# A change to a kernel

A Trainium2 kernel in raw Bass. Each change is traced through the code before it is run; then its result is given, and at the end why.

## The inputs

From the reference program:

~~~python
kernel_name = 'mk_flamingo_gated_d1_seqx_r4_957b65'
~~~

The reference program's inputs, by name, type and shape:

~~~text
x: float32 [4, 512, 512]
ctx_2048: float32 [4, 1601, 512]
g_xattn: float32 [1]
g_ffn: float32 [1]
L0_xattn_q_w: float32 [512, 512]
L0_xattn_q_b: float32 [512]
L0_xattn_k_w: float32 [512, 512]
L0_xattn_k_b: float32 [512]
L0_xattn_v_w: float32 [512, 512]
L0_xattn_v_b: float32 [512]
L0_xattn_k_img_w: float32 [512, 512]
L0_xattn_k_img_b: float32 [512]
L0_xattn_v_img_w: float32 [512, 512]
L0_xattn_v_img_b: float32 [512]
L0_xattn_o_w: float32 [512, 512]
L0_xattn_o_b: float32 [512]
L0_xattn_norm_q_w: float32 [512]
L0_xattn_norm_k_w: float32 [512]
L0_xattn_norm_k_img_w: float32 [512]
L0_ffn_w_gate: float32 [512, 8]
L0_ffn_w_gate_up: float32 [8, 512, 512]
L0_ffn_w_down: float32 [8, 256, 512]
L0_ffn_w_sh_gate_up: float32 [512, 2048]
L0_ffn_w_sh_down: float32 [1024, 512]
~~~

## The kernel

This version passes the check below.

~~~python
import numpy as np
from contextlib import ExitStack
import concourse.bass as bass
from concourse import mybir
F32 = mybir.dt.float32
F32R = mybir.dt.float32r
U32 = mybir.dt.uint32
ACT = mybir.ActivationFunctionType
ALU = mybir.AluOpType
AX = mybir.AxisListType
NB = 4
D = 512
LQ = 512
NTXT, NIMG = 1344, 257
NK = NTXT + NIMG
NKP = NK + 1
NKT = 13
SCALE = 1.0 / float(np.sqrt(np.float32(32.0)))
NE = 8
class Queue:
    def __init__(self, eng, sem):
        self.eng, self.sem, self.n, self.seen = eng, sem, 0, {}
    def wait(self, *handles):
        for h in handles:
            if h is not None and self.seen.get(h[0].name, 0) < h[1]:
                self.eng.wait_ge(*h)
                self.seen[h[0].name] = h[1]
    def do(self, fn, *waits, mark=True):
        self.wait(*waits)
        ins = fn(self.eng)
        if mark:
            ins.then_inc(self.sem, 1)
            self.n += 1
            return (self.sem, self.n)
        return None
    def dma(self, slot, fn, *waits):
        self.wait(*waits)
        fn(self.eng).then_inc(slot.sem, 16)
        slot.n += 16
        return (slot.sem, slot.n)
class Slot:
    def __init__(self, sem):
        self.sem, self.n = sem, 0
class Banks:
    def __init__(self, banks):
        self.banks, self.at, self.readers = banks, 0, [[] for _ in banks]
    def take(self):
        i = self.at % len(self.banks)
        self.at += 1
        r, self.readers[i] = self.readers[i], []
        return self.banks[i], i, r
    def read_by(self, i, handle):
        self.readers[i].append(handle)
def flamingo_program(nc, ap):
    ctx = ExitStack()
    with ctx:
        def sem(name):
            return ctx.enter_context(nc.semaphore(name))
        PE, DVE, ACTQ, POOL, SP = (Queue(e, sem(n)) for e, n in (
            (nc.tensor, "c_pe"), (nc.vector, "c_dve"), (nc.scalar, "c_act"), (nc.gpsimd, "c_pool"), (nc.sync, "c_sp")))
        slots = []
        def slot(name):
            slots.append(Slot(sem(name)))
            return slots[-1]
        def sb(stack, name, shape, dt):
            return stack.enter_context(nc.sbuf_tensor(name, shape, dt))
        ps = ctx.enter_context(nc.psum_tensor("ps", [128, 8, 512], F32))
        KHd = nc.dram_tensor("KHd", (NB, D, NKP), F32).ap()
        KLd = nc.dram_tensor("KLd", (NB, D, NKP), F32).ap()
        Vd = nc.dram_tensor("Vd", (NB, NK, D), F32).ap()
        QHd = nc.dram_tensor("QHd", (NB, D, LQ), F32).ap()
        QLd = nc.dram_tensor("QLd", (NB, D, LQ), F32).ap()
        def barrier():
            h = [(q.sem, q.n) for q in (PE, DVE, ACTQ, POOL) if q.n] + [(s.sem, s.n) for s in slots if s.n]
            for q in (PE, DVE, ACTQ, POOL, SP):
                q.wait(*h)
        def three(out, ah, al, bh, bl, first, last, *waits):
            PE.do(lambda e: e.matmul(out, ah, bh, start=first, stop=False), *waits, mark=False)
            PE.do(lambda e: e.matmul(out, ah, bl, start=False, stop=False), mark=False)
            return PE.do(lambda e: e.matmul(out, al, bh, start=False, stop=last), mark=last)
        ident = sb(ctx, "ident", [128, 128], F32)
        acc = sb(ctx, "acc", [128, 16, D], F32)
        tg = sb(ctx, "tg", [128, 2], F32)
        gin = sb(ctx, "gin", [128, 2], F32)
        st3 = sb(ctx, "st3", [128, 16, 12], F32)
        h_st3 = {}
        s_c = slot("s_c")
        h_id = SP.dma(s_c, lambda e: e.dma_start(ident[:], ap["ident"]))
        SP.dma(s_c, lambda e: e.dma_start(gin[:, 0:1], ap["g_xattn"].partition_broadcast(128)))
        h_g = SP.dma(s_c, lambda e: e.dma_start(gin[:, 1:2], ap["g_ffn"].partition_broadcast(128)))
        h_id = h_g
        h_tg = ACTQ.do(lambda e: e.activation(tg[:], gin[:], ACT.Tanh), h_g)
        Kst = [sb(ctx, "Kst0", [128, 4, NKP], F32R)]
        Qst = [sb(ctx, "Qst0", [128, 4, LQ], F32R)]
        kflat = Kst[0][:].rearrange("p a b -> p (a b)")
        def in_kst0(at, k, n):
            return kflat[:, at:at + k * n].rearrange("p (k n) -> p k n", k=k)
        mp = sb(ctx, "mp", [128, 16, 4], F32)
        mx = sb(ctx, "mx", [128, 16, 2], F32)
        mn = sb(ctx, "mn", [128, 16, 4], F32R)
        mrow = sb(ctx, "mrow", [16, LQ], F32R)
        p1 = ExitStack()
        bias = sb(p1, "bias", [128, 8, D], F32)
        QB, QNW, KB, KNW, VB, KIB, KINW, VIB = range(8)
        Whs = sb(p1, "Whs", [128, 4, 4, D], F32R)
        Wls = sb(p1, "Wls", [128, 4, 4, D], F32R)
        WQ, WK, WV, WKI, WVI = range(5)
        Wh = [in_kst0(0, 4, D)] + [Whs[:, i] for i in range(4)]
        Wl = [in_kst0(2048, 4, D)] + [Wls[:, i] for i in range(4)]
        raw = sb(p1, "raw", [128, 2, 4, 256], F32)
        wraw = raw[:].rearrange("p a b c -> p (a b c)").rearrange("p (k o) -> p k o", k=4)
        ch = sb(p1, "ch", [128, 2, 4, 256], F32R)
        cl = sb(p1, "cl", [128, 2, 4, 256], F32R)
        kf = sb(p1, "kf", [128, 4, D], F32)
        lnst = sb(p1, "lnst", [128, 16, 4], F32)
        vf = sb(p1, "vf", [128, 2, D], F32)
        junk = sb(p1, "junk", [128, D], F32)
        sth = sb(p1, "sth", [128, 2, 4, 258], F32R)
        stl = sb(p1, "stl", [128, 2, 4, 258], F32R)
        xn = sb(p1, "xn", [128, 2, D], F32)
        st = sb(p1, "st", [128, 8, 8], F32)
        bst = sb(p1, "bst", [128, 4, 6], F32)
        s_ob, s_ind = slot("s_ob"), slot("s_ind")
        s_b, s_x, s_x0, s_w = slot("s_b"), slot("s_x"), slot("s_x0"), slot("s_w")
        s_raw = [slot(f"s_raw{i}") for i in range(2)]
        s_st = [slot(f"s_st{i}") for i in range(2)]
        s_v = [slot(f"s_v{i}") for i in range(2)]
        xv = ap["x"].rearrange("b (t p) d -> p (b t) d", p=128)
        h_x = [SP.dma(s_x0, lambda e: e.dma_start(acc[:, 0:4, :], xv[:, 0:4, :]))]
        wsplit, wfree = {}, None
        def fetch_w(name):
            return SP.dma(s_w, lambda e: e.dma_start(wraw, ap[name].rearrange("(k p) o -> p k o", p=128)), wfree)
        def split_w(w, h):
            nonlocal wfree
            hh = ACTQ.do(lambda e: e.activation(Wh[w], wraw, ACT.Copy), h)
            wfree = DVE.do(lambda e: e.tensor_sub(Wl[w], wraw, Wh[w].bitcast(F32)), h, hh)
            wsplit[w] = (hh, wfree)
        split_w(WQ, fetch_w("q_wT"))
        names = ["q_b", "norm_q_w", "k_b", "norm_k_w", "v_b", "k_img_b", "norm_k_img_w", "v_img_b"]
        for i, n in enumerate(names):
            h_bias = SP.dma(s_b, lambda e: e.dma_start(bias[:, i, :], ap[n].partition_broadcast(128)))
        h_x += [SP.dma(s_x, lambda e: e.dma_start(acc[:, 4:16, :], xv[:, 4:16, :]))] * 3
        later_w = [(WK, "k_wT"), (WV, "v_wT"), (WKI, "k_img_wT"), (WVI, "v_img_wT")]
        ra = Banks([0, 1])
        mm, tr = Banks(range(2, 6)), Banks(range(6, 8))
        nst = 0
        st_last = [None] * 8
        def rms_root(src, rows, row_wait):
            nonlocal nst
            r = nst % 8
            nst += 1
            a = ACTQ.do(lambda e: e.activation(junk[:rows], src, ACT.Square, accum_out=st[:rows, r, 0:1]),
                        row_wait, st_last[r], (ACTQ.sem, ACTQ.n))
            b_ = DVE.do(lambda e: e.tensor_scalar(st[:rows, r, 1:2], st[:rows, r, 0:1], 1.0 / D, 1e-6, ALU.mult, ALU.add), a)
            return r, ACTQ.do(lambda e: e.activation(st[:rows, r, 2:3], st[:rows, r, 1:2], ACT.Sqrt), b_)
        def rms_scale(src, rows, root, parts):
            r, c = root
            d = DVE.do(lambda e: e.reciprocal(st[:rows, r, 3:4], st[:rows, r, 2:3]), c)
            for p0, p1_, nw in parts:
                h = DVE.do(lambda e: e.scalar_tensor_tensor(src[p0:p1_], src[p0:p1_], st[p0:p1_, r, 3:4], bias[p0:p1_, nw, :], ALU.mult, ALU.mult), d)
            st_last[r] = h
            return h
        kf_free, vf_free = [None] * 4, [None] * 2
        st_free = [[] for _ in range(2)]
        nkf = nvf = 0
        def transposed(src, rows, src_wait, hi, lo, dst_waits, extra=False):
            bank, i, free = tr.take()
            for g in range(4):
                h = PE.do(lambda e, g=g: e.transpose(ps[:, bank, g * 128:g * 128 + rows], src[:, g * 128:g * 128 + 128], ident[:rows, :rows]),
                          src_wait, h_id, *free, mark=(g == 3))
            v = ps[:, bank, :].rearrange("p (g s) -> p g s", g=4)[:, :, 0:rows]
            a = ACTQ.do(lambda e: e.activation(hi, v, ACT.Copy), h, *dst_waits)
            d = DVE.do(lambda e: e.tensor_sub(lo, v, hi.bitcast(F32)), a, *dst_waits)
            tr.read_by(i, a)
            tr.read_by(i, d)
            return a, d, h
        xn_free = [None] * 2
        ch_free = [None] * 2
        q_pending = []
        q_done = []
        def finish_q(b, t, slot3, hnorm):
            s, c0 = (t // 2) % 2, 128 * (t % 2)
            a, d, ht = transposed(kf[:, slot3, :], 128, hnorm, sth[:, s, :, c0:c0 + 128], stl[:, s, :, c0:c0 + 128], st_free[s])
            kf_free[slot3] = ht
            q_done.extend([a, d])
            if t % 2:
                for src, dst in ((sth, QHd), (stl, QLd)):
                    st_free[s] = [SP.dma(s_st[s], lambda e, src=src, dst=dst: e.dma_start(
                        dst[b].rearrange("(k p) s -> p k s", p=128)[:, :, 256 * s:256 * s + 256], src[:, s, :, 0:256].bitcast(F32)), *q_done)]
                q_done.clear()
        h_ln = {}
        def ln_stats(b):
            for k in range(4 * b, 4 * b + 4):
                a = DVE.do(lambda e: e.bn_stats(bst[:, k % 4, :], acc[:, k, :]), h_x[b])
            for k in range(4 * b, 4 * b + 4):
                a = DVE.do(lambda e: e.bn_aggr(lnst[:, k, 0:2], bst[:, k % 4, :]), a)
            v = lnst[:, 4 * b:4 * b + 4, :]
            a = DVE.do(lambda e: e.tensor_scalar(v[:, :, 2], v[:, :, 1], 1e-5, None, ALU.add), a)
            c = ACTQ.do(lambda e: e.activation(v[:, :, 3], v[:, :, 2], ACT.Sqrt), a)
            h_ln[b] = DVE.do(lambda e: e.reciprocal(v[:, :, 2], v[:, :, 3]), c)
        h_xn, h_xT, roots, scaled, h_q1 = {}, {}, {}, {}, {}
        KF = {}
        for i in range(-2, 18):
            k = i + 2
            if k < 16:
                if k % 4 == 0:
                    ln_stats(k // 4)
                h_xn[k] = DVE.do(lambda e: e.tensor_scalar(xn[:, k % 2, :], acc[:, k, :], lnst[:, k, 0:1], lnst[:, k, 2:3], ALU.subtract, ALU.mult),
                                 h_ln[k // 4], xn_free[k % 2])
            k = i + 1
            if 0 <= k < 16:
                xs = k % 2
                a, d, ht = transposed(xn[:, xs, :], 128, h_xn[k], ch[:, xs, :, 0:128], cl[:, xs, :, 0:128], [ch_free[xs]])
                xn_free[xs] = ht
                h_xT[k] = (a, d)
            k = i
            if 0 <= k < 16:
                xs = k % 2
                bank, bi, free = mm.take()
                for kk in range(4):
                    hq = three(ps[:, bank, :], ch[:, xs, kk, 0:128], cl[:, xs, kk, 0:128], Wh[WQ][:, kk, :], Wl[WQ][:, kk, :],
                               kk == 0, kk == 3, *h_xT[k], *wsplit[WQ], *free)
                ch_free[xs] = hq
                s3 = KF[k] = nkf % 4
                nkf += 1
                h = DVE.do(lambda e: e.tensor_tensor(kf[:, s3, :], ps[:, bank, :], bias[:, QB, :], ALU.add), hq, h_bias, kf_free[s3])
                mm.read_by(bi, h)
                roots[k] = rms_root(kf[:, s3, :], 128, h)
            k = i - 1
            if 0 <= k < 16:
                scaled[k] = rms_scale(kf[:, KF[k], :], 128, roots[k], [(0, 128, QNW)])
            k = i - 2
            if 0 <= k < 16:
                finish_q(k // 4, k % 4, KF[k], scaled[k])
            if i >= 0 and i % 3 == 0 and later_w:
                w_on_way = (later_w[0][0], fetch_w(later_w.pop(0)[1]))
            if i > 0 and i % 3 == 2 and w_on_way:
                split_w(*w_on_way)
                w_on_way = None
        s_k2 = [[slot(f"s_k2{i}{j}") for j in range(2)] for i in range(2)]
        s_q2 = [slot(f"s_q2{i}") for i in range(2)]
        s_v2 = [slot(f"s_v2{i}") for i in range(2)]
        s_m2 = [slot(f"s_m2{i}") for i in range(2)]
        s_c2 = slot("s_c2")
        NG = 4 * NB
        kst_free = [[] for _ in range(2)]
        qst_free = [[] for _ in range(2)]
        vg_free = [[] for _ in range(2)]
        h_k, h_q, h_v = {}, {}, {}
        def load_group(G, *waits):
            b, g, s = G // 4, G % 4, G % 2
            rows = slice(128 * g, 128 * g + 128)
            def head_rows(d):
                return d[b, rows, :].rearrange("(j p) s -> p j s", p=32)
            def load_k(jp):
                for p0, d in ((0, KHd), (32, KHd), (64, KLd)):
                    h_k[G, jp] = SP.dma(s_k2[s][jp], lambda e: e.dma_start(
                        Kst[s][p0:p0 + 32, 2 * jp:2 * jp + 2, :].bitcast(F32), head_rows(d)[:, 2 * jp:2 * jp + 2, :]), *kst_free[s], *waits)
            load_k(0)
            for p0, d in ((0, QHd), (32, QLd), (64, QHd)):
                h_q[G] = SP.dma(s_q2[s], lambda e: e.dma_start(Qst[s][p0:p0 + 32].bitcast(F32), head_rows(d)), *qst_free[s], *waits)
            load_k(1)
        def load_values(G):
            b, g, s = G // 4, G % 4, G % 2
            rows = slice(128 * g, 128 * g + 128)
            SP.dma(s_v2[s], lambda e: e.dma_start(
                Vg[s][:, 0:12, :], Vd[b, 0:1536, rows].rearrange("(t p) d -> p t d", p=128)), *vg_free[s])
            h_v[G] = SP.dma(s_v2[s], lambda e: e.dma_start(Vg[s][0:65, 12, :], Vd[b, 1536:NK, rows]))
        CH = [(0, 512), (512, 1024), (1024, NTXT), (NTXT, NKP)]
        mdone = {}
        def max_units(G):
            s = G % 2
            last = {}
            units = []
            for j in range(4):
                for qt in range(4):
                    for c, (c0, c1) in enumerate(CH):
                        def unit(qt=qt, j=j, c=c, c0=c0, c1=c1):
                            bank, i, free = ra.take()
                            h = PE.do(lambda e: e.matmul(ps[:, bank, 0:c1 - c0], Qst[s][0:96, j, 128 * qt:128 * qt + 128],
                                                         Kst[s][0:96, j, c0:c1], start=True, stop=True), h_k[G, j // 2], h_q[G], *free)
                            h = DVE.do(lambda e: e.reduce_max(mp[:, 4 * qt + j, c:c + 1], ps[:, bank, 0:c1 - c0], AX.X), h, last.get("mpfree"))
                            ra.read_by(i, h)
                            last["h"] = h
                            last["pe"] = (PE.sem, PE.n)
                        units.append(unit)
            hs = []
            def negated():
                a = DVE.do(lambda e: e.tensor_reduce(mx[:, :, 0], mp[:, :, 0:3], axis=AX.X, op=ALU.max), last["h"], mdone.get(("mn", G - 1)))
                b_ = DVE.do(lambda e: e.tensor_copy(mx[:, :, 1], mp[:, :, 3]), last["h"])
                for k in range(2):
                    c = DVE.do(lambda e, k=k: e.tensor_scalar(mn[:, :, 2 * k], mx[:, :, k], -1.0, None, ALU.mult), a, b_)
                    hs.append(DVE.do(lambda e, k=k: e.scalar_tensor_tensor(mn[:, :, 2 * k + 1], mx[:, :, k], -1.0, mn[:, :, 2 * k].bitcast(F32), ALU.mult, ALU.subtract), c))
            def rows_of_m():
                bank, i, free = ra.take()
                for qt in range(4):
                    h = PE.do(lambda e, qt=qt: e.transpose(ps[0:16, bank, 128 * qt:128 * qt + 128],
                                                           mn[:, 4 * qt:4 * qt + 4, :].bitcast(F32), ident[:]), *hs, *free, mark=(qt == 3))
                mdone[("mn", G)] = h
                h = DVE.do(lambda e: e.tensor_copy(mrow[:], ps[0:16, bank, :]), h, mdone.get(("row", G - 1)))
                ra.read_by(i, h)
                for j in range(4):
                    mdone[G] = SP.dma(s_m2[s], lambda e, j=j: e.dma_start(Qst[s][96:100, j, :].bitcast(F32), mrow[4 * j:4 * j + 4, :].bitcast(F32)), h, *qst_free[s])
                mdone[("row", G)] = mdone[G]
            return units, negated, rows_of_m
        raw_free = [[wfree], [wfree]]
        ctf = ap["ctxT"]
        k_pending = []
        nchunk = 0
        def finish_k(b, c, j, rows, s, s3, hnorm, last, width):
            c0 = 128 * j
            a, d, ht = transposed(kf[:rows, s3, :], rows, hnorm, sth[:, s, :, c0:c0 + rows], stl[:, s, :, c0:c0 + rows], st_free[s])
            kf_free[s3] = ht
            k_done.extend([a, d])
            if c == 6:
                for q, dst in ((ACTQ, sth), (DVE, stl)):
                    if q is ACTQ:
                        k_done.append(q.do(lambda e, dst=dst: e.activation(dst[:, s, :, rows:rows + 1], dst[:, s, :, rows - 1:rows].bitcast(F32), ACT.Copy), a))
                    else:
                        k_done.append(q.do(lambda e, dst=dst: e.tensor_copy(dst[:, s, :, rows:rows + 1], dst[:, s, :, rows - 1:rows].bitcast(F32)), d))
            if last:
                for src, dst in ((sth, KHd), (stl, KLd)):
                    st_free[s] = [SP.dma(s_st[s], lambda e, src=src, dst=dst: e.dma_start(
                        dst[b].rearrange("(k p) s -> p k s", p=128)[:, :, 256 * c:256 * c + width],
                        src[:, s, :, 0:width].bitcast(F32)), *k_done)]
                k_done.clear()
        k_done = []
        h_indk, hx = [], scaled[15]
        xflat = xn[96:100].rearrange("p a b -> p (a b)")
        for c0, c1 in ((0, NKP // 2), (NKP // 2, NKP)):
            h = SP.dma(s_ind, lambda e: e.dma_start(xflat[:, 0:c1 - c0], ap["ind"][:, c0:c1]), hx, *xn_free)
            for j in range(4):
                hx = ACTQ.do(lambda e: e.activation(Kst[0][96:100, j, c0:c1], xflat[:, 0:c1 - c0], ACT.Copy), h, *wsplit[WQ], hq)
        h_indk.append(hx)
        units0, rows0_due = [], False
        chunks = [(b, c) for b in range(NB) for c in range(7)]
        h_raw, h_split = {}, {}
        def load_chunk(n):
            (b, c), s = chunks[n], n % 2
            w = 256 if c < 6 else 65
            h_raw[n] = SP.dma(s_raw[s], lambda e: e.dma_start(
                raw[:, s, :, 0:w], ctf[b].rearrange("(k p) s -> p k s", p=128)[:, :, 256 * c:256 * c + w]), *raw_free[s])
        def split_chunk(n):
            (b, c), s = chunks[n], n % 2
            w = 256 if c < 6 else 65
            hh = ACTQ.do(lambda e: e.activation(ch[:, s, :, 0:w], raw[:, s, :, 0:w], ACT.Copy), h_raw[n], ch_free[s])
            hl = POOL.do(lambda e: e.tensor_tensor(cl[:, s, :, 0:w], raw[:, s, :, 0:w], ch[:, s, :, 0:w].bitcast(F32), ALU.subtract), h_raw[n], hh, ch_free[s])
            raw_free[s] = [hh, hl]
            h_split[n] = (hh, hl)
        h_xb = []
        obb = bias[:, QB, :]
        h_ob = SP.dma(s_ob, lambda e: e.dma_start(obb, ap["o_b"].partition_broadcast(128)), scaled[15])
        load_chunk(0)
        load_chunk(1)
        split_chunk(0)
        for b in range(NB):
            for c in range(7):
                n = 256 if c < 6 else 65
                s = nchunk % 2
                if (b, c) == (1, 1):
                    load_group(0, *[(q.sem, q.n) for q in s_st])
                    units0, negated0, rows0 = max_units(0)
                hh, hl = h_split[nchunk]
                if nchunk + 1 < len(chunks):
                    split_chunk(nchunk + 1)
                if nchunk + 2 < len(chunks):
                    load_chunk(nchunk + 2)
                nchunk += 1
                for j in range(2 if c < 6 else 1):
                    rows = 128 if c < 6 else 65
                    t = 2 * c + j
                    if t < 10:
                        parts = [(0, 128, WK, WV, KB, KNW, VB)]
                    elif t == 10:
                        parts = [(0, 64, WK, WV, KB, KNW, VB), (64, 128, WKI, WVI, KIB, KINW, VIB)]
                    else:
                        parts = [(0, rows, WKI, WVI, KIB, KINW, VIB)]
                    s3 = nkf % 4
                    nkf += 1
                    hk = []
                    for p0, p1_, wk, wv, kb, knw, vb in parts:
                        bank, i, free = mm.take()
                        for kk in range(4):
                            hm = three(ps[:rows, bank, :], ch[:, s, kk, 128 * j:128 * j + rows], cl[:, s, kk, 128 * j:128 * j + rows],
                                       Wh[wk][:, kk, :], Wl[wk][:, kk, :], kk == 0, kk == 3, hh, hl, *wsplit[wk], *free)
                        h = DVE.do(lambda e, s3=s3, bank=bank, p0=p0, p1_=p1_, kb=kb: e.tensor_tensor(
                            kf[p0:p1_, s3, :], ps[p0:p1_, bank, :], bias[p0:p1_, kb, :], ALU.add), hm, kf_free[s3])
                        mm.read_by(i, h)
                        hk.append(h)
                    hn = rms_scale(kf[:rows, s3, :], rows, rms_root(kf[:rows, s3, :], rows, hk[-1]), [(p[0], p[1], p[5]) for p in parts])
                    if k_pending:
                        finish_k(*k_pending.pop())
                    sv = nvf % 2
                    nvf += 1
                    for p0, p1_, wk, wv, kb, knw, vb in parts:
                        bank, i, free = mm.take()
                        for kk in range(4):
                            hm = three(ps[:rows, bank, :], ch[:, s, kk, 128 * j:128 * j + rows], cl[:, s, kk, 128 * j:128 * j + rows],
                                       Wh[wv][:, kk, :], Wl[wv][:, kk, :], kk == 0, kk == 3, *wsplit[wv], *free)
                        h = DVE.do(lambda e, sv=sv, bank=bank, p0=p0, p1_=p1_, vb=vb: e.tensor_tensor(
                            vf[p0:p1_, sv, :], ps[p0:p1_, bank, :], bias[p0:p1_, vb, :], ALU.add), hm, vf_free[sv])
                        mm.read_by(i, h)
                    vf_free[sv] = SP.dma(s_v[sv], lambda e, b=b, t=t, rows=rows, sv=sv: e.dma_start(
                        Vd[b, 128 * t:128 * t + rows, :], vf[:rows, sv, :]), h)
                    ch_free[s] = hm
                    k_pending.append((b, c, j, rows, s, s3, hn, j == 1 or c == 6, n if c < 6 else 66))
                    if units0:
                        for _ in range(2):
                            units0.pop(0)()
                        if not units0:
                            negated0()
                            rows0_due = True
                    elif rows0_due:
                        rows0()
                        rows0_due = False
                    if t < 4:
                        k = 4 * b + t
                        h_xb.append(DVE.do(lambda e: e.scalar_tensor_tensor(acc[:, k, :], obb, tg[:, 0:1], acc[:, k, :], ALU.mult, ALU.add), h_ob, h_tg, *h_xn.values()))
        finish_k(*k_pending.pop())
        p1.close()
        barrier()
        p2 = ExitStack()
        Kst.append(sb(p2, "Kst1", [128, 4, NKP], F32R))
        Qst.append(sb(p2, "Qst1", [128, 4, LQ], F32R))
        Vg = [sb(p2, f"Vg{i}", [128, NKT, 128], F32) for i in range(2)]
        P = [sb(p2, f"P{i}", [128, 4, LQ], F32) for i in range(4)]
        sacc = sb(p2, "sacc", [128, 4, LQ], F32)
        aTh = sb(p2, "aTh", [128, 4, LQ], F32R)
        aTl = sb(p2, "aTl", [128, 4, LQ], F32R)
        Woh = sb(p2, "Woh", [128, 4, D], F32R)
        Wol = sb(p2, "Wol", [128, 4, D], F32R)
        woraw = P[1]
        rt = sb(p2, "rt", [128, D], F32)
        ot = sb(p2, "ot", [128, D], F32)
        oi = sb(p2, "oi", [128, D], F32)
        rr = sb(p2, "rr", [128, D], F32)
        pp = sb(p2, "pp", [128, D], F32)
        ones = sb(p2, "ones", [128, 32], F32)
        load_values(0)
        indf = P[0][96:100].rearrange("p a b -> p (a b)")[:, 0:NKP]
        SP.dma(s_c2, lambda e: e.dma_start(indf, ap["ind"]))
        h_wo = SP.dma(s_c2, lambda e: e.dma_start(woraw[:], ap["o_wT"].rearrange("(k p) o -> p k o", p=128)))
        h_ind = h_wo
        load_group(1)
        load_values(1)
        h_ones = DVE.do(lambda e: e.memset(ones[:], 1.0))
        for j in range(4):
            h = ACTQ.do(lambda e: e.activation(Kst[1][96:100, j, :], indf, ACT.Copy), h_ind)
        h_indk.append(h)
        a = ACTQ.do(lambda e: e.activation(Woh[:], woraw[:], ACT.Copy), h_wo)
        h_wos = DVE.do(lambda e: e.tensor_sub(Wol[:], woraw[:], Woh[:].bitcast(F32)), a)
        rb = Banks([2, 3, 4])
        ra.banks.append(5)
        ra.readers.append([])
        p_free = [[h_indk[1]], [h_wos], [], []]
        npt = 0
        o_free = []
        a_free = []
        ON_POOL = (0, 1, 2, 4, 5, 7, 8)
        shared = {"sacc": None, "ot": None, "o": [], "a": []}
        def project_tile(b, t, h6):
            k = 4 * b + t
            bank, i, free = ra.take()
            for kk in range(4):
                h = three(ps[:, bank, :], aTh[:, kk, 128 * t:128 * t + 128], aTl[:, kk, 128 * t:128 * t + 128],
                          Woh[:, kk, :], Wol[:, kk, :], kk == 0, kk == 3, *h6, h_wos, *free)
            d = DVE.do(lambda e: e.scalar_tensor_tensor(acc[:, k, :], ps[:, bank, :], tg[:, 0:1], acc[:, k, :], ALU.mult, ALU.add), h, h_xb[k])
            ra.read_by(i, d)
            d = DVE.do(lambda e: e.bn_stats(st3[:, k, 0:6], acc[:, k, :]), d)
            h_st3[k] = DVE.do(lambda e: e.bn_aggr(st3[:, k, 6:8], st3[:, k, 0:6]), d)
            shared["a"] = [h]
        def group(G):
            g, s = G % 4, G % 2
            pslot, hexp, at_end = {}, {}, {}
            h_sacc = [None]
            def scores(kt, j):
                m = 128 if kt < 12 else 65
                if j == 0:
                    pslot[kt], hexp[kt] = (NKT * G + kt) % 4, []
                pt = P[pslot[kt]]
                bank, i, free = rb.take()
                h = PE.do(lambda e: e.matmul(ps[:m, bank, :], Kst[s][0:100, j, 128 * kt:128 * kt + m], Qst[s][0:100, j, :],
                                             start=True, stop=True), h_k[G, j // 2], h_q[G], h_indk[s], mdone[G], *free)
                if kt == 12 and j == 3:
                    kst_free[s] = qst_free[s] = [h]
                h = ACTQ.do(lambda e: e.activation(pt[:m, j, :], ps[:m, bank, :], ACT.Exp, scale=SCALE), h, *p_free[pslot[kt]])
                rb.read_by(i, h)
                hexp[kt].append(h)
            def heads(bank, w, pt, p0, p1_, first, last, *waits):
                for j in range(4):
                    h = PE.do(lambda e: e.matmul(ps[32 * j:32 * j + 32, bank, :], w(j), pt[p0:p1_, j, :], start=first, stop=last,
                                                 tile_position=(p0, 32 * j)), *waits, *(shared["o"] if first else []), mark=(j == 3))
                return h
            def weigh(kt, p0, p1_, first, last):
                h = heads(6, lambda j: Vg[s][p0:p1_, kt, 32 * j:32 * j + 32], P[pslot[kt]], p0, p1_, first, last, h_v[G], *hexp[kt])
                p_free[pslot[kt]] = p_free_pool.pop((G, kt), []) + [h]
                return h
            def total(kt, p0, p1_, first, last):
                h = heads(7, lambda j: ones[p0:p1_, :], P[pslot[kt]], p0, p1_, first, last, h_ones, *hexp[kt])
                p_free[pslot[kt]] = [h]
                return h
            def add_on_pool(kt):
                i = ON_POOL.index(kt)
                if i == 0:
                    return
                x = P[pslot[ON_POOL[0]]] if i == 1 else sacc
                w = hexp[ON_POOL[0]] if i == 1 else [h_sacc[0]]
                h = h_sacc[0] = POOL.do(lambda e: e.tensor_tensor(sacc[:], x[:], P[pslot[kt]][:], ALU.add), *w, *hexp[kt], shared["sacc"])
                p_free_pool[G, kt] = [h]
                if i == 1:
                    p_free_pool[G, ON_POOL[0]] = [h]
            def pool_total():
                h = heads(7, lambda j: ones[:, :], sacc, 0, 128, False, True, h_sacc[0])
                shared["sacc"] = h
                h1 = ACTQ.do(lambda e: e.activation(ot[:], ps[:, 6, :], ACT.Copy), h, shared["ot"])
                h2 = ACTQ.do(lambda e: e.activation(rt[:], ps[:, 7, :], ACT.Copy), h, shared["ot"])
                shared["o"] = [h1, h2]
                at_end["txt"] = h2
            def end(h):
                h2 = at_end["txt"]
                h1 = DVE.do(lambda e: e.tensor_tensor(oi[:], ps[:, 6, :], rt[:], ALU.mult), h, h2, *shared.get("h6", []))
                h3 = DVE.do(lambda e: e.tensor_tensor(ot[:], ot[:], ps[:, 7, :], ALU.mult), h, h2)
                h4 = DVE.do(lambda e: e.tensor_tensor(pp[:], rt[:], ps[:, 7, :], ALU.mult), h, h2)
                shared["o"] = [h1, h3, h4]
                hr, out = [], []
                def inverse(c):
                    cs = slice(128 * c, 128 * c + 128)
                    hr.append(DVE.do(lambda e: e.reciprocal(rr[:, cs], pp[:, cs]), h4))
                def normalise():
                    hc = POOL.do(lambda e: e.tensor_tensor(oi[:], oi[:], ot[:], ALU.add), h1, h3)
                    hd = POOL.do(lambda e: e.tensor_tensor(oi[:], oi[:], rr[:], ALU.mult), hc, hr[-1])
                    shared["ot"] = hd
                    out.append(hd)
                def split():
                    he = ACTQ.do(lambda e: e.activation(aTh[:, g, :], oi[:], ACT.Copy), out[0], *shared["a"])
                    hf = POOL.do(lambda e: e.tensor_tensor(aTl[:, g, :], oi[:], aTh[:, g, :].bitcast(F32), ALU.subtract), he, *shared["a"])
                    shared["h6"] = [he, hf]
                later[2] += [lambda: inverse(0)]
                later[3] += [lambda: inverse(1)]
                later[4] += [lambda: inverse(2)]
                later[5] += [lambda: inverse(3), normalise]
                later[7] += [split]
                if g == 3:
                    for t in range(4):
                        later[8 + t // 2] += [lambda t=t: project_tile(G // 4, t, shared["h6"])]
            return scores, weigh, total, add_on_pool, pool_total, end
        later = [[] for _ in range(NKT)]
        p_free_pool = {}
        units = []
        for step in range(NKT * NG + 2):
            G, kt = divmod(step, NKT)
            def unit(n):
                for _ in range(n):
                    if units:
                        units.pop(0)()
                        if not units:
                            negated()
            if kt == 0 and G < NG:
                cur = group(G)
                if G + 1 < NG:
                    units, negated, rows = max_units(G + 1)
            n = 1 if kt >= 2 else 0
            if G < NG:
                scores = cur[0]
                for j in range(4):
                    scores(kt, j)
                    unit(n)
                if kt - 1 in ON_POOL:
                    cur[3](kt - 1)
                while later[kt]:
                    later[kt].pop(0)()
            if step >= 2:
                pG, pk = divmod(step - 2, NKT)
                if pk == 0:
                    past = cur
                _, weigh, total, add_on_pool, pool_total, end = past
                if pk < 10:
                    weigh(pk, 0, 128, pk == 0, False)
                    unit(n)
                    if pk not in ON_POOL:
                        total(pk, 0, 128, pk == 3, False)
                        unit(n)
                    unit(n if kt % 2 else 0)
                    if pk == 9:
                        weigh(10, 0, 64, False, True)
                        unit(2)
                        total(10, 0, 64, False, False)
                        unit(64)
                        pool_total()
                elif pk == 10:
                    weigh(10, 64, 128, True, False)
                    if pG + 1 < NG:
                        rows()
                    total(10, 64, 128, True, False)
                elif pk == 11:
                    weigh(11, 0, 128, False, False)
                    total(11, 0, 128, False, False)
                else:
                    weigh(12, 0, 65, False, True)
                    h = total(12, 0, 65, False, True)
                    vg_free[pG % 2] = [h]
                    end(h)
                    if pG + 2 < NG:
                        load_values(pG + 2)
            if kt == 12 and G + 2 < NG:
                load_group(G + 2)
        for x in later:
            while x:
                x.pop(0)()
        p2.close()
        barrier()
        p3 = ExitStack()
        xTh = sb(p3, "xTh", [128, 4, 2048], F32R)
        xTl = sb(p3, "xTl", [128, 4, 2048], F32R)
        gur = [sb(p3, f"gur{i}", [128, 4, 512], F32) for i in range(1)]
        dnr = [sb(p3, f"dnr{i}", [128, 2, 512], F32) for i in range(1)]
        guh = [in_kst0(0, 4, 512), sb(p3, "guh1", [128, 4, 512], F32R)]
        gul = [in_kst0(2048, 4, 512), sb(p3, "gul1", [128, 4, 512], F32R)]
        dnh = [in_kst0(4096, 2, 512), sb(p3, "dnh1", [128, 2, 512], F32R)]
        dnl = [in_kst0(5120, 2, 512), sb(p3, "dnl1", [128, 2, 512], F32R)]
        ah = [Qst[0][:, 0:2, :], Qst[0][:, 2:4, :]]
        al = [sb(p3, f"al{i}", [128, 2, 512], F32R) for i in range(2)]
        sg = sb(p3, "sg", [128, 2, 512], F32)
        af = sb(p3, "af", [128, 2, 512], F32)
        xn3 = sb(p3, "xn3", [128, 2, D], F32)
        gtr = sb(p3, "gtr", [128, 4, NE], F32)
        gth = sb(p3, "gth", [128, 4, NE], F32R)
        gtl = sb(p3, "gtl", [128, 4, NE], F32R)
        iot = sb(p3, "iot", [128, NE], F32)
        lrow = sb(p3, "lrow", [NE, 4, 512], F32)
        cmb = sb(p3, "cmb", [128, 16, NE], F32)
        lg = sb(p3, "lg", [128, 16, NE], F32)
        lm = sb(p3, "lm", [128, 16, NE], F32)
        li = sb(p3, "li", [128, 16, NE], U32)
        wt = sb(p3, "wt", [128, 16, 8], F32)
        s_c3, s_gu, s_out = slot("s_c3"), slot("s_gu"), slot("s_out")
        SP.dma(s_c3, lambda e: e.dma_start(iot[:], ap["iota8"]))
        h_gt = SP.dma(s_c3, lambda e: e.dma_start(gtr[:], ap["w_gate"].rearrange("(k p) n -> p k n", p=128)))
        a = ACTQ.do(lambda e: e.activation(gth[:], gtr[:], ACT.Copy), h_gt)
        h_gts = DVE.do(lambda e: e.tensor_sub(gtl[:], gtr[:], gth[:].bitcast(F32)), a)
        NX = 12
        raw3_free = []
        wx_free = [[], []]
        h_wx = {}
        def load_expert(x):
            nonlocal raw3_free
            s = ORDER.index(x) % 2
            if x < NE:
                h = SP.dma(s_gu, lambda e: e.dma_start(gur[0][:], ap["w_gate_up"][x].rearrange("(k p) f -> p k f", p=128)), *raw3_free)
                h = SP.dma(s_gu, lambda e: e.dma_start(dnr[0][:], ap["w_down"][x].rearrange("(k p) h -> p k h", p=128)))
            else:
                y = x - NE
                w = ap["w_sh_gate_up"].rearrange("(k p) f -> p k f", p=128)
                SP.dma(s_gu, lambda e: e.dma_start(gur[0][:, :, 0:256], w[:, :, 256 * y:256 * y + 256]), *raw3_free)
                SP.dma(s_gu, lambda e: e.dma_start(gur[0][:, :, 256:512], w[:, :, 1024 + 256 * y:1280 + 256 * y]))
                h = SP.dma(s_gu, lambda e: e.dma_start(dnr[0][:], ap["w_sh_down"][256 * y:256 * y + 256, :].rearrange("(k p) h -> p k h", p=128)))
            a = ACTQ.do(lambda e: e.activation(guh[s][:, :, :], gur[0][:], ACT.Copy), h, *wx_free[s])
            b_ = ACTQ.do(lambda e: e.activation(dnh[s][:, :, :], dnr[0][:], ACT.Copy), h)
            lo = DVE if x == ORDER[0] else POOL
            c = lo.do(lambda e: e.tensor_tensor(gul[s][:, :, :], gur[0][:], guh[s][:, :, :].bitcast(F32), ALU.subtract), a, *wx_free[s])
            d = lo.do(lambda e: e.tensor_tensor(dnl[s][:, :, :], dnr[0][:], dnh[s][:, :, :].bitcast(F32), ALU.subtract), b_)
            raw3_free = [a, b_, c, d]
            h_wx[x] = [a, b_, c, d]
        ORDER = [8, 9, 10, 11] + list(range(NE))
        a = DVE.do(lambda e: e.tensor_scalar(st3[:, :, 8], st3[:, :, 7], 1e-5, None, ALU.add), h_st3[15])
        c = ACTQ.do(lambda e: e.activation(st3[:, :, 9], st3[:, :, 8], ACT.Sqrt), a)
        h_rs = DVE.do(lambda e: e.reciprocal(st3[:, :, 10], st3[:, :, 9]), c)
        load_expert(ORDER[0])
        tr3 = Banks([5, 6])
        h_xt, xn3_free, h_xn3 = [], [None] * 2, {}
        def normed(k):
            xs = k % 2
            h_xn3[k] = DVE.do(lambda e: e.tensor_scalar(xn3[:, xs, :], acc[:, k, :], st3[:, k, 6:7], st3[:, k, 10:11], ALU.subtract, ALU.mult), h_rs, xn3_free[xs])
        normed(0)
        for k in range(16):
            xs = k % 2
            bank, i, free = tr3.take()
            for g in range(4):
                h = PE.do(lambda e: e.transpose(ps[:, bank, 128 * g:128 * g + 128], xn3[:, xs, 128 * g:128 * g + 128], ident[:]), h_xn3[k], *free, mark=(g == 3))
            xn3_free[xs] = h
            if k + 1 < 16:
                normed(k + 1)
            v = ps[:, bank, :].rearrange("p (g s) -> p g s", g=4)
            hi, lo = xTh[:, :, 128 * k:128 * k + 128], xTl[:, :, 128 * k:128 * k + 128]
            a = ACTQ.do(lambda e: e.activation(hi, v, ACT.Copy), h)
            d = DVE.do(lambda e: e.tensor_sub(lo, v, hi.bitcast(F32)), a)
            tr3.read_by(i, a)
            tr3.read_by(i, d)
            h_xt.append((a, d))
        h_lg = []
        def route(tb):
            bank, i, free = up3.take()
            for kk in range(4):
                h = three(ps[0:NE, bank, :], gth[:, kk, :], gtl[:, kk, :], xTh[:, kk, 512 * tb:512 * tb + 512], xTl[:, kk, 512 * tb:512 * tb + 512],
                          kk == 0, kk == 3, *h_xt[4 * tb + 3], h_gts, *free)
            d = DVE.do(lambda e: e.tensor_copy(lrow[:, tb, :], ps[0:NE, bank, :]), h)
            up3.read_by(i, d)
            return d
        def logits_across(tb, d):
            for t in range(4):
                k = 4 * tb + t
                h_lg.append(PE.do(lambda e: e.transpose(ps[:, 7, NE * k:NE * k + NE], lrow[:, tb, 128 * t:128 * t + 128], ident[0:NE, 0:NE]), d))
        def combine_weights():
            a = DVE.do(lambda e: e.tensor_copy(lg[:].rearrange("p k n -> p (k n)"), ps[:, 7, 0:16 * NE]), h_lg[-1])
            for k in range(16):
                m = DVE.do(lambda e: e.max(lm[:, k, :], lg[:, k, :]), a)
            for k in range(16):
                m = DVE.do(lambda e: e.max_index(li[:, k, :], lm[:, k, :], lg[:, k, :]), m)
            a = DVE.do(lambda e: e.tensor_sub(wt[:, :, 0], lm[:, :, 1], lm[:, :, 0]), m)
            c = ACTQ.do(lambda e: e.activation(wt[:, :, 1], wt[:, :, 0], ACT.Exp), a)
            a = DVE.do(lambda e: e.tensor_scalar(wt[:, :, 2], wt[:, :, 1], 1.0, None, ALU.add), c)
            a = DVE.do(lambda e: e.reciprocal(wt[:, :, 3], wt[:, :, 2]), a)
            a = DVE.do(lambda e: e.tensor_scalar(wt[:, :, 4], wt[:, :, 3], tg[:, 1:2], None, ALU.mult), a)
            a = DVE.do(lambda e: e.tensor_tensor(wt[:, :, 5], wt[:, :, 4], wt[:, :, 1], ALU.mult), a)
            a = DVE.do(lambda e: e.tensor_copy(wt[:, :, 6:8], li[:, :, 0:2]), a)
            for k in range(16):
                d = DVE.do(lambda e: e.tensor_scalar(lg[:, k, :], iot[:], wt[:, k, 7:8], wt[:, k, 5:6], ALU.is_equal, ALU.mult), a, h_gt)
                d = DVE.do(lambda e: e.tensor_scalar(cmb[:, k, :], iot[:], wt[:, k, 6:7], wt[:, k, 4:5], ALU.is_equal, ALU.mult), a)
            return DVE.do(lambda e: e.tensor_tensor(cmb[:], cmb[:], lg[:], ALU.add), d)
        h_cmb = None
        up3, dn3 = Banks([0, 1, 2, 3]), Banks([4, 5, 6])
        for i, b_ in ((1, 0), (2, 1)):
            dn3.readers[i] = tr3.readers[b_]
        a_free3 = [[], []]
        sg_free, af_free = [None] * 2, [[] for _ in range(2)]
        pend = None
        acc_last = [None] * 16
        nstep = 0
        def down(n, tb, s, hact):
            x, w = ORDER[n], n % 2
            for t in range(4):
                bank, i, free = dn3.take()
                k = 4 * tb + t
                for kk in range(2):
                    h = three(ps[:, bank, :], ah[s][:, kk, 128 * t:128 * t + 128], al[s][:, kk, 128 * t:128 * t + 128],
                              dnh[w][:, kk, :], dnl[w][:, kk, :], kk == 0, kk == 1, *hact, *h_wx[x], *free)
                sc = cmb[:, k, x:x + 1] if x < NE else tg[:, 1:2]
                d = DVE.do(lambda e: e.scalar_tensor_tensor(acc[:, k, :], ps[:, bank, :], sc, acc[:, k, :], ALU.mult, ALU.add), h, acc_last[k], h_xn3[k], h_cmb)
                dn3.read_by(i, d)
                acc_last[k] = d
            a_free3[s] = [h]
            if tb == 3:
                wx_free[w] = [h]
                if n + 2 < NX:
                    load_expert(ORDER[n + 2])
            if n == NX - 1:
                for t in range(4):
                    k = 4 * tb + t
                    SP.dma(s_out, lambda e, k=k: e.dma_start(ap["out"].rearrange("b (t p) d -> p (b t) d", p=128)[:, k, :], acc[:, k, :]), acc_last[k])
        load_expert(ORDER[1])
        for n, x in enumerate(ORDER):
            w = n % 2
            for tb in range(4):
                s = nstep % 2
                nstep += 1
                hact = []
                for f in range(2):
                    got = []
                    for half in range(2):
                        bank, i, free = up3.take()
                        c0 = 256 * half + 128 * f
                        for kk in range(4):
                            h = three(ps[:, bank, :], guh[w][:, kk, c0:c0 + 128], gul[w][:, kk, c0:c0 + 128],
                                      xTh[:, kk, 512 * tb:512 * tb + 512], xTl[:, kk, 512 * tb:512 * tb + 512], kk == 0, kk == 3,
                                      *h_wx[x], *h_xt[4 * tb + 3], *free)
                        got.append((bank, i, h))
                    (bg, ig, hg), (bu, iu, hu) = got
                    a = ACTQ.do(lambda e, f=f, bg=bg: e.activation(sg[:, f, :], ps[:, bg, :], ACT.Silu), hg, sg_free[f])
                    up3.read_by(ig, a)
                    d = DVE.do(lambda e, f=f, bu=bu: e.tensor_tensor(af[:, f, :], sg[:, f, :], ps[:, bu, :], ALU.mult), a, hu, *af_free[f])
                    up3.read_by(iu, d)
                    sg_free[f] = d
                    c = ACTQ.do(lambda e, f=f, s=s: e.activation(ah[s][:, f, :], af[:, f, :], ACT.Copy), d, *a_free3[s])
                    g_ = DVE.do(lambda e, f=f, s=s: e.tensor_sub(al[s][:, f, :], af[:, f, :], ah[s][:, f, :].bitcast(F32)), c, *a_free3[s])
                    af_free[f] = [g_]
                    hact += [c, g_]
                if pend:
                    down(*pend)
                if n == 0:
                    d = route(tb)
                    if tb:
                        logits_across(tb - 1, d_route)
                    d_route = d
                if n == 1 and tb == 0:
                    logits_across(3, d_route)
                    h_cmb = combine_weights()
                pend = (n, tb, s, hact)
        down(*pend)
        SP.wait((s_out.sem, s_out.n))
        for s in slots:
            SP.wait((s.sem, s.n))
        p3.close()
def kernel(**inputs):
    import concourse.bacc as _bacc
    from concourse.bass_utils import run_bass_kernel_spmd as _run
    def X(n):
        return np.asarray(inputs[n])
    c = X("ctx_2048")
    ctxT = np.ascontiguousarray(np.concatenate([c[:, NIMG:], c[:, :NIMG]], axis=1).transpose(0, 2, 1))
    ind = np.zeros((4, NKP), np.float32)
    ind[0:2, :NTXT] = 1.0
    ind[2:4, NTXT:] = 1.0
    arrays = {
        "x": X("x"), "ctxT": ctxT, "g_xattn": X("g_xattn"), "g_ffn": X("g_ffn"),
        "ident": np.eye(128, dtype=np.float32), "ind": ind,
        "iota8": np.ascontiguousarray(np.broadcast_to(np.arange(8, dtype=np.float32), (128, 8))),
        "w_gate": X("L0_ffn_w_gate"), "w_gate_up": X("L0_ffn_w_gate_up"), "w_down": X("L0_ffn_w_down"),
        "w_sh_gate_up": X("L0_ffn_w_sh_gate_up"), "w_sh_down": X("L0_ffn_w_sh_down"),
    }
    for n in ("q_b", "k_b", "v_b", "k_img_b", "v_img_b", "o_b", "norm_q_w", "norm_k_w", "norm_k_img_w"):
        arrays[n] = X("L0_xattn_" + n)
    for n in ("q_w", "k_w", "v_w", "k_img_w", "v_img_w", "o_w"):
        arrays[n + "T"] = np.ascontiguousarray(X("L0_xattn_" + n).T)
    nc = _bacc.Bacc("TRN2", target_bir_lowering=False, num_devices=1)
    ins, ap = {}, {}
    for name, a in arrays.items():
        a = np.ascontiguousarray(a)
        ins["in_" + name] = a
        ap[name] = nc.dram_tensor("in_" + name, a.shape, mybir.dt.from_np(a.dtype), kind="ExternalInput").ap()
    ap["out"] = nc.dram_tensor("out_0", (NB, LQ, D), F32, kind="ExternalOutput").ap()
    flamingo_program(nc, ap)
    r = _run(nc, [ins], core_ids=[0])
    return r.results[0]["out_0"]
~~~

## The check

Each version is built for the chip and then run in the instruction-level simulator with its race detector on. The run must end, and the outputs must be finite and agree with the reference within bounds. A version can fail by a data race, a semaphore race, a deadlock, NaN or inf, wrong values, a read of memory that it has not written, or a refusal by the build. The simulator fills memory that was never written with NaN and refuses most reads of bytes that still belong to an earlier tile.

## Change 1, to the kernel above

~~~diff
--- before.py
+++ after.py
@@ -547,61 +547,74 @@
         later = [[] for _ in range(NKT)]
         p_free_pool = {}
         units = []
+        UST, UEND = 2, 12
         for step in range(NKT * NG + 2):
             G, kt = divmod(step, NKT)
-            def unit(n):
-                for _ in range(n):
-                    if units:
-                        units.pop(0)()
-                        if not units:
-                            negated()
             if kt == 0 and G < NG:
                 cur = group(G)
                 if G + 1 < NG:
                     units, negated, rows = max_units(G + 1)
-            n = 1 if kt >= 2 else 0
-            if G < NG:
-                scores = cur[0]
-                for j in range(4):
-                    scores(kt, j)
-                    unit(n)
-                if kt - 1 in ON_POOL:
-                    cur[3](kt - 1)
-                while later[kt]:
-                    later[kt].pop(0)()
+            quota = -(-len(units) // (UEND - kt)) if UST <= kt < UEND else 0
+            slots_left = 7
+            def unit():
+                nonlocal quota, slots_left
+                n = -(-quota // slots_left)
+                slots_left -= 1
+                quota -= n
+                for _ in range(n):
+                    units.pop(0)()
+                    if not units:
+                        negated()
             if step >= 2:
                 pG, pk = divmod(step - 2, NKT)
                 if pk == 0:
                     past = cur
                 _, weigh, total, add_on_pool, pool_total, end = past
+            if G < NG:
+                scores = cur[0]
+                scores(kt, 0)
+                unit()
+                scores(kt, 1)
+                unit()
+            if step >= 2:
                 if pk < 10:
                     weigh(pk, 0, 128, pk == 0, False)
-                    unit(n)
-                    if pk not in ON_POOL:
-                        total(pk, 0, 128, pk == 3, False)
-                        unit(n)
-                    unit(n if kt % 2 else 0)
                     if pk == 9:
                         weigh(10, 0, 64, False, True)
-                        unit(2)
-                        total(10, 0, 64, False, False)
-                        unit(64)
-                        pool_total()
                 elif pk == 10:
                     weigh(10, 64, 128, True, False)
                     if pG + 1 < NG:
                         rows()
+                else:
+                    weigh(pk, 0, 128 if pk == 11 else 65, False, pk == 12)
+            unit()
+            if G < NG:
+                scores(kt, 2)
+                unit()
+                scores(kt, 3)
+                unit()
+                if kt - 1 in ON_POOL:
+                    cur[3](kt - 1)
+            if step >= 2:
+                if pk < 10 and pk not in ON_POOL:
+                    total(pk, 0, 128, pk == 3, False)
+                if pk == 9:
+                    total(10, 0, 64, False, False)
+                    pool_total()
+                if pk == 10:
                     total(10, 64, 128, True, False)
-                elif pk == 11:
-                    weigh(11, 0, 128, False, False)
+                if pk == 11:
                     total(11, 0, 128, False, False)
-                else:
-                    weigh(12, 0, 65, False, True)
+                if pk == 12:
                     h = total(12, 0, 65, False, True)
                     vg_free[pG % 2] = [h]
                     end(h)
                     if pG + 2 < NG:
                         load_values(pG + 2)
+            unit()
+            while G < NG and later[kt]:
+                later[kt].pop(0)()
+            unit()
             if kt == 12 and G + 2 < NG:
                 load_group(G + 2)
         for x in later:
~~~

### Trace

1. The diff, in order.
   - `UST, UEND = 2, 12`, `quota`, `slots_left` and a new `unit()` spread the 64 max-units over steps kt 2..11. They touch the `ra` banks 0, 1, 5, plus `mp`, `mx` and `mn`.
   - The `past = cur` selection moves ahead of the scores.
   - `scores(kt, 0)` and `scores(kt, 1)` now come before `weigh`, and `scores(kt, 2)` and `scores(kt, 3)` after it. Banks 2, 3, 4, 6 and the `P` slots are touched.
   - `add_on_pool(kt - 1)`, printed as `cur[3](kt - 1)`, now follows `weigh(pk, ...)`. It touches `P`, `sacc` and `p_free_pool`.
   - The `total` calls, `pool_total`, `end` and `load_values` move to the end of the step. They touch bank 7, `ot`, `rt` and `vg_free`.
   - The `later[kt]` callbacks move after `end`.

2. Quota, with real numbers. At G=0, kt=0 `units` holds 4*4*4 = 64 entries.
   - kt=2: ceil(64/10)=7, leaving 57. kt=3: ceil(57/9)=7, leaving 50. kt=4: ceil(50/8)=7, leaving 43. kt=5: ceil(43/7)=7, leaving 36.
   - kt=6 to 10 take 6 each, leaving 6. kt=11: ceil(6/1)=6, leaving 0.
   - The calls of `unit()` per step are: after scores 0, after scores 1, after the weigh block, after scores 2, after scores 3, after the totals, and after `later`. That is seven, equal to `slots_left = 7`, so there is no division by zero and the quota is used up.
   - `negated()` runs once, at kt=11. `rows()` runs at pk=10, which is kt=12, and waits on `*hs`, by then holding four handles. For G=15 and the tail the list is empty and n is 0. The counting is sound.

3. Does a max-unit of group G+1 use inputs that are not loaded yet? `load_group(G + 2)` is still issued at kt=12, and each unit waits on `h_k[G, j // 2]` and `h_q[G]`. `kst_free[s] = qst_free[s] = [h]` is set at scores(12, 3), before that load in the same step. The units on `Kst[(G+1)%2]` finished at kt=11, earlier on the same PE queue, and MATMULs complete in program order (the Trainium skill's TensorE page). Closed.

4. Banks 6 and 7. At pk=9 (kt=11) the PE order is weigh(9), weigh(10, 0:64), scores, total(9), total(10, 0:64), then the sacc heads. `pool_total` reads bank 6 after handle h of the last bank-7 matmul, which is later on PE than weigh(10, 0:64). At kt=12, weigh(10, 64:128, True) opens bank 6 with `shared["o"]` = [h1, h2]. `total(10, 64, 128, True)` opens bank 7 with the same waits. `end` at kt=1 sets [h1, h3, h4], and weigh(0) at kt=2 and total(3) at kt=5 wait on them. No collision appears here.

5. Slots of `P`. `pslot[kt] = (NKT * G + kt) % 4`, so tile at step T shares a slot with tile T-4. The tile weighed at step T is T-2, in another slot, so splitting scores around `weigh` does not alter `p_free` of the slot being filled. Early use of tile 10 at kt=11 touches slot (T-1)%4, also different.

6. The release of a `P` slot to the next exp. `weigh` does `p_free[pslot[kt]] = p_free_pool.pop((G, kt), []) + [h]`. The pool handles come from `add_on_pool`: `p_free_pool[G, kt] = [h]`, and for i == 1 also `p_free_pool[G, ON_POOL[0]] = [h]`. Is each entry in the dictionary before its pop?
   - Tile 1: added at kt=2, weighed at kt=3, present.
   - Tile 2: added at kt=3, weighed at kt=4, present.
   - Tile 4: added at kt=5, weighed at kt=6, present. Tile 8: added at kt=9, weighed at kt=10, present.
   - Tile 0: `add_on_pool(0)` at kt=1 returns at once, since `if i == 0: return`. Its entry is written only by `add_on_pool(1)`, at kt=2. `weigh(0)` is also at kt=2 (pk=0).
   Before the change, `cur[3](1)` came first in that step. Now `weigh(0, ...)` comes after scores(2, 1), and `cur[3](1)` after scores(2, 3). The pop for (G, 0) therefore returns the default `[]`, and the entry written afterwards is never taken.

7. Consequence at G=0. After kt=2, `p_free[0]` is [h of weigh(0)], a PE handle only. At kt=4, `scores(4, 0)` has `pslot[4] = 0`, and ACT issues exp into `P[0][:, 0, :]`. It waits on the score matmul and on `*p_free[0]`. Meanwhile POOL's first add computes `sacc = P[0] + P[1]`, reading all of `P[0]` over 4*512 = 2048 elements per partition.

8. Does some other wait carry POOL's first add to ACT before kt=4's exp?
   - The PE score matmul waits on `h_k`, `h_q`, `h_indk`, `mdone`, and the `rb` reader, which is an ACT handle. None comes from POOL.
   - PE's weigh(0), weigh(1) and total calls wait on `hexp`, `h_v`, `h_ones` and `shared["o"]`. PE first waits on the sacc chain in `pool_total`, at kt=11.
   - ACT's own earlier exps: tile 2 uses `p_free[2]`, tile 3 uses `p_free[3]`, both empty at G=0. Tile 5 is the first to wait on POOL, through the entry for tile 1, and comes after tile 4's exps.
   - DVE units wait on PE and `mdone`, not on POOL; the `later` lists are empty in the first group.
   Nothing orders ACT's write of `P[0]` behind POOL's read. The same gap recurs in each group, with slots G*13 % 4. The earlier group's POOL normalise and split work precedes nothing here, since that group's callbacks run at kt=5 and 7 and depend on older handles.

9. How close is it in time? The Trainium skill's GPSIMD reference measures a two-input fp32 add at N=2048 as 4497 ns. Exps for tiles 2 and 3 are eight ACT instructions, by the ScalarE page about 186 + 0.833*512 ≈ 613 ns each, roughly 4.9 µs. The margin is small and rests on timing, not on a semaphore. Values may still be right on a given schedule, but the accesses are unordered.

10. Remaining places. `sacc` reuse waits on `shared["sacc"]`; `vg_free` is set before `load_values(pG + 2)`; `end` fills `later[2]` onwards at kt=1, before those indices are drained. These hold. No allocation, dtype or engine operand changes, so nothing new faces the build, and no wait targets an increment issued behind it in a cycle.

11. Weighing: the counts, banks and loads hold. The one fault is the lost POOL handle for tile 0, met first at G=0, kt=4: ACT's exp into `P[0]` against POOL's read of `P[0]`, with no ordering on any path. The race detector is expected to report it before any value comparison.

Verdict before the run: it fails with a data race (chance of passing: 4 in 100).

### Result

The version failed with a data race.

~~~text
RaceCondition: Single-core race (core 0)
WRITE(P0) without proper synchronization with prior op READ(P0) which is Pool instruction #34, but this WRITE is only synchronized with Pool instructions through #33.
Prior Instruction I-4843 :  PL TensorTensor wait:S[c_act]>=283 out=[dt.float32@sacc_set:[[2048, 128], [1, 2048]]] in=[dt.float32@P0_set:[[2048, 128], [1, 2048]], dt.float32@P1_set:[[2048, 128], [1, 2048]]] op=AluOpType.add  update:S[c_pool]++1
Current Instruction I-4909 : ACT Activation wait:S[c_pe]>=310 out=[dt.float32@P0_set:[[2048, 128], [1, 512]]] in=[dt.float32@ps_set+1536:[[4096, 128], [1, 512]], 0, 0.1767766983220412, 0] func=ActivationFunctionType.Exp  update:S[c_act]++1
~~~

## Trying a fix

Step 6 found this fault, and step 7 its collision: Pool instruction #34, I-4843, is the first add reading `P0`; I-4909 is the ACT exp whose `P0` write carries only c_pe>=310. The repair files tile 0's Pool handle before `weigh` pops it.

~~~diff
--- before.py
+++ after.py
@@ -577,4 +577,6 @@
                 scores(kt, 1)
                 unit()
+                if kt - 1 in ON_POOL:
+                    cur[3](kt - 1)
             if step >= 2:
                 if pk < 10:
@@ -594,6 +596,4 @@
                 scores(kt, 3)
                 unit()
-                if kt - 1 in ON_POOL:
-                    cur[3](kt - 1)
             if step >= 2:
                 if pk < 10 and pk not in ON_POOL:
~~~

At kt=2 `add_on_pool(1)` now files the handle under (G, 0) before `weigh(0, ...)` pops it, so the exp of tile 4 waits for Pool. The add needs only exps of tiles 0 and 1, issued in earlier steps, so no waiting cycle arises. The split scores and units stay as changed. A second fault hidden behind this race remains possible, but banks 6 and 7 and the other `P` releases recount cleanly. Chance of passing: 91 in 100.

The patched version passed the check.

The pass confirms that filing tile 0's handle before its pop cures the fault; the patched version was not run on a chip. It adds no order beyond the passing kernel's and gives up only the add's place after `weigh`. "The add needs only exps of tiles 0 and 1" is false after G=0: it also waits on `shared["sacc"]`, set at kt=11 of the group before, so no cycle arises.

## Why change 1 failed

The code and the message give the rule: an exp that refills a `P` slot needs a wait covering every earlier reader, Pool's included. In the kernel before the change, `cur[3](1)` ran ahead of `weigh(0)`, so the pop found the handle. The Trainium skill's architecture overview calls unsynchronised access by two engines a real hazard, so the result on a chip can be wrong, depending on timing (not run).

The trace in hindsight. Step 6 decided it, and steps 7 and 8 followed it to the colliding pair.

Step 2 is false where it says `*hs` is "by then holding four handles". The loop `for k in range(2)` appends one handle per trip, so there are two; the wait is sound either way.

Step 3 names the wrong buffer for its purpose: `load_group(G + 2)` refills `Kst[G % 2]`, whose max-units ran during the group before, or before the barrier for G=0. Its conclusion stands.

Step 9 is false in "roughly 4.9 µs" for exps that run back to back. The page it cites has such ACTIVATEs overlap by about 93 ns, so eight would take about 4.2 µs, less than the add's 4497 ns. Its conclusion, that no semaphore holds the exp back, stands.

The failing result settles the doubt of step 8: no indirect wait carried the Pool read to ACT. It does not test the claim that the gap recurs in later groups. The pass of the patched version bears out steps 3 to 5 and 10 in their conclusions, as far as the check reaches.

To carry over. When a change reorders calls that pass release handles through a dictionary with a default such as `pop(key, [])`, check for every key that gets an entry, especially one filed by another key's call, that the write still runs before the pop.
